# Carry between neighbouring edge chunks moved from extra PE matmuls to a DVE add into the aggregation buffer, with the waits and schedule constants adjusted

A Trainium2 kernel in raw Bass, reviewed for correctness before it was run.

## The reference

~~~python
import numpy as np
import jax
import jax.numpy as jnp
def _softmax(x, axis=-1):
    return jax.nn.softmax(x, axis=axis)
def _gelu(x):
    return jax.nn.gelu(x, approximate=True)
def _silu(x):
    return jax.nn.silu(x)
def _sigmoid(x):
    return jax.nn.sigmoid(x)
def _layernorm(x, axis=-1, eps=1e-05):
    m = jnp.mean(x, axis=axis, keepdims=True)
    v = jnp.var(x, axis=axis, keepdims=True)
    return (x - m) / jnp.sqrt(v + eps)
def _scatter_add(tgt, idx, src, axis=0):
    return tgt.at[idx].add(src)
def _segment_sum(src, seg, n):
    return jax.ops.segment_sum(src, seg, n)
kernel_name = 'mk_gnn_resnorm_d1_gnn_r8_0c96a6'
def setup_inputs(seed: int=0):
    np.random.seed(seed)
    _w = jnp.asarray
    def _rec_inputs():
        import jax
        import jax.numpy as jnp
        _gk = jax.random.key(seed)
        x = -0.0006008 + 1.001 * jax.random.normal(jax.random.fold_in(_gk, 1), (6250, 128), jnp.float32)
        src = jax.random.randint(jax.random.fold_in(_gk, 2), (200000,), 0, 6250, jnp.int32)
        dst = jax.random.randint(jax.random.fold_in(_gk, 3), (200000,), 0, 6250, jnp.int32)
        _o = jnp.argsort(dst, stable=True)
        src = src[_o]
        dst = dst[_o]
        edge_type_65 = jax.random.randint(jax.random.fold_in(_gk, 12), (200000,), 0, 65, jnp.int32)
        return (x, src, dst, edge_type_65)
    x, src, dst, edge_type_65 = _rec_inputs()
    def _L0_gnn_setup():
        import jax, jax.numpy as jnp
        import numpy as np
        EPS = 1e-05
        key = jax.random.key(seed)
        ks = jax.random.split(key, 10)
        N, E, F_IN, F_OUT, R = (2500, 80000, 128, 128, 65)
        x = jax.random.normal(ks[0], (N, F_IN), dtype=jnp.float32)
        edge_index = jax.random.randint(ks[1], (2, E), 0, N, dtype=jnp.int64)
        edge_type = jax.random.randint(ks[2], (E,), 0, R, dtype=jnp.int64)
        s = 1.0 / np.sqrt(F_IN)
        W_rel = jax.random.normal(ks[3], (R, F_IN, F_OUT), dtype=jnp.float32) * s
        W_root = jax.random.normal(ks[4], (F_IN, F_OUT), dtype=jnp.float32) * s
        bias = jax.random.normal(ks[5], (F_OUT,), dtype=jnp.float32) * s
        W_res = jax.random.normal(ks[6], (F_IN, F_OUT), dtype=jnp.float32) * s
        b_res = jax.random.normal(ks[7], (F_OUT,), dtype=jnp.float32) * s
        gamma = jnp.ones((F_OUT,), dtype=jnp.float32)
        beta = jnp.zeros((F_OUT,), dtype=jnp.float32)
        return {'x': x, 'edge_index': edge_index, 'edge_type': edge_type, 'W_rel': W_rel, 'W_root': W_root, 'bias': bias, 'W_res': W_res, 'b_res': b_res, 'gamma': gamma, 'beta': beta}
    _L0_gnn_all = _L0_gnn_setup()
    _L0_gnn_in = {k: v for k, v in _L0_gnn_all.items() if k in ('W_rel', 'W_root', 'bias', 'W_res', 'b_res', 'gamma', 'beta')}
    del _L0_gnn_all
    return {'x': x, 'src': src, 'dst': dst, 'edge_type_65': edge_type_65, 'L0_gnn_W_rel': _L0_gnn_in['W_rel'], 'L0_gnn_W_root': _L0_gnn_in['W_root'], 'L0_gnn_bias': _L0_gnn_in['bias'], 'L0_gnn_W_res': _L0_gnn_in['W_res'], 'L0_gnn_b_res': _L0_gnn_in['b_res'], 'L0_gnn_gamma': _L0_gnn_in['gamma'], 'L0_gnn_beta': _L0_gnn_in['beta']}
def reference(x, src, dst, edge_type_65, L0_gnn_W_rel, L0_gnn_W_root, L0_gnn_bias, L0_gnn_W_res, L0_gnn_b_res, L0_gnn_gamma, L0_gnn_beta):
    import jax
    import jax.numpy as jnp
    def _L0_gnn_ref(x, edge_index, edge_type, W_rel, W_root, bias, W_res, b_res, gamma, beta):
        import jax, jax.numpy as jnp
        import numpy as np
        EPS = 1e-05
        N, F_in = x.shape
        R = W_rel.shape[0]
        src, dst = (edge_index[0], edge_index[1])
        seg = dst * R + edge_type
        msrc = x[src]
        sums = jax.ops.segment_sum(msrc, seg, num_segments=N * R).reshape(N, R, F_in)
        cnt = jax.ops.segment_sum(jnp.ones_like(seg, dtype=x.dtype), seg, num_segments=N * R).reshape(N, R, 1)
        agg = sums / jnp.maximum(cnt, 1.0)
        conv = jnp.einsum('nri,rio->no', agg, W_rel) + x @ W_root + bias
        h = conv + x @ W_res + b_res
        mean = h.mean(axis=0)
        var = jnp.mean(jnp.square(h - mean), axis=0)
        h = (h - mean) * jax.lax.rsqrt(var + EPS) * gamma + beta
        return jax.nn.relu(h)
    edge_index = jnp.stack([src, dst])
    x = _layernorm(x + _L0_gnn_ref(x, edge_index, edge_type_65, L0_gnn_W_rel, L0_gnn_W_root, L0_gnn_bias, L0_gnn_W_res, L0_gnn_b_res, L0_gnn_gamma, L0_gnn_beta), axis=-1)
    return x
_drawn_inputs = setup_inputs
def setup_inputs(seed=0):
    import zlib
    import numpy as np
    out = dict(_drawn_inputs(seed))
    spreads = {'L0_gnn_gamma': (1.0, 0.2), 'L0_gnn_beta': (0.0, 0.1)}
    factors = {}
    for name, (base, spread) in spreads.items():
        noise = np.random.default_rng([zlib.crc32(name.encode()), seed]).standard_normal(out[name].shape)
        drawn = base * np.exp(spread * noise) if base else spread * noise
        out[name] = jnp.asarray(drawn.astype(out[name].dtype))
    for name, factor in factors.items():
        out[name] = (out[name] * factor).astype(out[name].dtype)
    return out
~~~

## The kernel before

This version passed the check below.

Parts that the change does not touch are left out, as marked.

~~~python
from contextlib import ExitStack
import concourse.bass as bass
from concourse import mybir
import numpy as np
F32 = mybir.dt.float32
F32R = mybir.dt.float32r
BF16 = mybir.dt.bfloat16
F16 = mybir.dt.float16
I32 = mybir.dt.int32
ALU = mybir.AluOpType
ACT = mybir.ActivationFunctionType
AX = mybir.AxisListType
ENG = mybir.EngineType
P = 128
GC = 16
TC = 128
SLOTS = 6
WIN = 72
HALO = 64
SB = 16
RING = 18
NOH = 10
NPS = 6
HI_AHEAD = 12
LO_AHEAD = 4
UP = 6
CMAX = 12
TFIRST = 7
PE_CMP = 70
DVE_READ = 36
DVE_SEG = 40
DVE_CMP = 76
DVE_SUM = 94
DVE_W = 96
WARM = 20
DROWS = 3
PE_ROWS = 108
DVE_COLS = 114
PE_OFFS = 116
DVE_OFFS = 122
SCALE = 27720.0
EPS = 1e-5
CLAMPED = "the offsets are clamped to the aggregation region when they are made"
def ceil_div(a, b):
    return -(-a // b)
def gnn(nc, x, src, dst, et, w_rel, w_root, bias, w_res, b_res, gamma, beta, out):
    N, F = x.shape
    E = src.shape[0]
    R = w_rel.shape[0]
    assert F == P and w_rel.shape[1] == P and w_rel.shape[2] == P
    NCH = ceil_div(E, P)
    ELAST = E - (NCH - 1) * P
    G = ceil_div(NCH, GC)
    NPAIR = G // 2
    NTL = ceil_div(NCH, TC)
    NR = NCH - (NTL - 1) * TC
    GT = TC // GC
    GLAST = ceil_div(NR, GC)
    assert G % 2 == 0 and NTL >= 2 and NPAIR >= 3 and 0 < ELAST < P
    W6 = SLOTS * R
    OW = (SLOTS + 1) * R + 1
    GN = WIN + SLOTS
    PREG = 2 * GN * R
    XT = N // P
    NREM = N - XT * P
    assert XT % 4 == 0 and 0 < NREM
    XPIECE = XT // 4
    NROOT = XT // 4 + 1
    IW = OW // 3
    assert OW == 3 * IW
    HB = 2 * IW
    NBLK = ceil_div(N, HB)
    HW = 2 * HALO + P
    EW = HALO + P
    GK = 2048
    NGK = E // GK
    GREM = E - NGK * GK
    assert ELAST == HALO and HALO % SB == 0
    NT = ceil_div(N, P)
    NLAST = N - (NT - 1) * P
    BG = 7
    assert BG - DROWS == 4
    NB = NT // BG
    assert NB * BG == NT and NB > 3
    BNC = 250
    assert N % BNC == 0
    EARLY = N // BNC - 1
    LAST_G = 2 * (NPAIR - 1)
    xtab = nc.dram_tensor("xtab", (N, 2 * F), F32, kind="Internal").ap()
    hinit = nc.dram_tensor("hinit", (P, N), F32, kind="Internal").ap()
    def last_of_group(c):
        return c % GC == GC - 1 or c == NCH - 1
    def pair_len(p):
        return min(2 * GC, NCH - p * 2 * GC)
    def row_loads(t):
        return 8 + 5 * t if t < NTL - 1 else 8 + 5 * (NTL - 2) + 7
    with ExitStack() as ctx:
        def sb(name, shape, dt):
            return ctx.enter_context(nc.sbuf_tensor(name, shape, dt))
        def pb(name, shape, dt):
            return ctx.enter_context(nc.psum_tensor(name, shape, dt))
        def sem(name):
            return ctx.enter_context(nc.semaphore(name))
        wsb = sb("wsb", [P, R * F], F32)
        agg = sb("agg", [P, 2 * PREG], F32)
        H = sb("H", [P, N + WIN], F32)
        xg = [sb(f"xg{s}", [P, 2 * F], F32R) for s in range(RING)]
        onehot = [sb(f"onehot{s}", [P, OW], F32R) for s in range(NOH)]
        srcr = sb("srcr", [P, P], I32)
        dsth = sb("dsth", [P, HW], I32)
        eth = sb("eth", [P, HW], I32)
# ... lines 112 to 131 left out
        NFL = 2 * NTL + NTL * GT
# ... lines 133 to 151 left out
        NS = 3
# ... lines 153 to 157 left out
        XST = (XT + 1) * 2 * F
# ... lines 159 to 167 left out
        WLO = R - RING
# ... lines 169 to 193 left out
        NCMP = 2 * HALO // SB
        NXT = len(xTs)
        assert 2 * NXT == NPS and UP <= NROOT and UP * 4 <= 2 * XPIECE and XPIECE == 4 * NXT and NCMP == 8
        assert UP == NPS and 4 * (NROOT - UP) + 3 <= 2 * GC
        CNT_PAIR = PE_CMP // (2 * GC)
        TURN_PAIR = PE_ROWS // (2 * GC)
# ... lines 200 to 221 left out
        src_rdy = sem("src_rdy")
        first_hi = sem("first_hi")
        first_lo = sem("first_lo")
        rows_rdy = sem("rows_rdy")
        identb_rdy = sem("identb_rdy")
        cmp_rdy = sem("cmp_rdy")
        cmp_used = sem("cmp_used")
        count_rdy = sem("count_rdy")
        raw_free = sem("raw_free")
        turn_ps = sem("turn_ps")
        colsT_rdy = sem("colsT_rdy")
        offc_rdy = sem("offc_rdy")
        off_ps = sem("off_ps")
        offs_rdy = sem("offs_rdy")
        oh_rdy = sem("oh_rdy")
        gath = [sem(f"gath{s}") for s in range(RING)]
        agg_ps = sem("agg_ps")
        evac = sem("evac")
        root_tr = sem("root_tr")
        root_xT = sem("root_xT")
        root_ps = sem("root_ps")
        root_h = sem("root_h")
        wsum_rdy = sem("wsum_rdy")
        up_h = sem("up_h")
        hinit_out = sem("hinit_out")
        trans_ps = sem("trans_ps")
        h_add = sem("h_add")
        h_tmp = sem("h_tmp")
        bn_step = sem("bn_step")
        dstep = sem("dstep")
        bad_rdy = sem("bad_rdy")
        bad_ps = sem("bad_ps")
        flag_rdy = sem("flag_rdy")
        g_hin = sem("g_hin")
        g_turn = sem("g_turn")
        pool_turn = sem("pool_turn")
        sp_turn = sem("sp_turn")
# ... lines 259 to 300 left out
        def colvec(a):
            return a.rearrange("(p a) -> p a", a=1)
        def registers(ap, engine, hi):
            return nc.values_load_multi_w_load_instructions(
                ap, engines=[engine], min_val=0, max_val=hi, skip_runtime_bounds_check_because=CLAMPED)[1]
# ... lines 306 to 316 left out
        GMM = ceil_div(R, 4)
        def rows_in_sbuf(c):
            return xg[c % RING]
        def agg_group(g):
            base, n = (g // 2 % 2) * PREG, (g % 2) * GN
            return agg[:, base:base + PREG].rearrange("f (r n) -> f r n", r=R)[:, :, n:n + GN]
        @block.sync
        def _(sp):
            def load_rows(t):
                a, n = t * TC * P, TC * P
                def rows(vec, lo, hi):
                    return vec[lo:hi].rearrange("(c e) -> c e", e=P)
                if t == 0:
                    sp.dma_start(dend[:], dst[E - 1:E].rearrange("(a e) -> a e", a=1).to_broadcast([P, 1])).then_inc(rows_in, 16)
                if t < NTL - 1:
                    sp.dma_start(srcr[:], rows(src, a, a + n)).then_inc(rows_in, 16)
                    for tile, vec in ((dsth, dst), (eth, et)):
                        if t == 0:
                            sp.dma_start(tile[0:1, HALO:P], vec[0:HALO].rearrange("(a e) -> a e", a=1)).then_inc(rows_in, 16)
                            sp.dma_start(tile[1:TC, 0:P], rows(vec, HALO, n - HALO)).then_inc(rows_in, 16)
                        else:
                            sp.dma_start(tile[:, 0:P], rows(vec, a - HALO, a - HALO + n)).then_inc(rows_in, 16)
                        sp.dma_start(tile[:, P:HW], rows(vec, a + HALO, a + HALO + n)).then_inc(rows_in, 16)
                    return
                m = NR - 1
                b = a + m * P
                sp.dma_start(srcr[0:m, :], rows(src, a, b)).then_inc(rows_in, 16)
                sp.dma_start(srcr[m:m + 1, 0:ELAST], src[b:E].rearrange("(a e) -> a e", a=1)).then_inc(rows_in, 16)
                for tile, vec in ((dsth, dst), (eth, et)):
                    sp.dma_start(tile[0:NR, 0:P], rows(vec, a - HALO, E)).then_inc(rows_in, 16)
                    sp.dma_start(tile[0:m, P:HW], rows(vec, a + HALO, E)).then_inc(rows_in, 16)
                sp.dma_start(dsth[m:m + 1, P:HW], dpad[0:1, :]).then_inc(rows_in, 16)
# ... lines 349 to 360 left out
            for q in range(5):
                sp.wait_ge(lo_rdy, q + 1)
                sp.wait_ge(hi_rdy, q + 1)
                if q < 4:
                    lo, hi = q * XPIECE, (q + 1) * XPIECE
                    sp.dma_start(xtab[0:XT * P, :].rearrange("(p t) f -> p t f", t=XT)[:, lo:hi, :],
                                 pieces[:, lo:hi, :]).then_inc(tab_out if q < 3 else tab_rest, 16)
                else:
                    sp.dma_start(xtab[XT * P:N, :], pieces[0:NREM, XT, :]).then_inc(tab_rest, 16)
# ... lines 370 to 372 left out
            load_rows(1)
            sp.wait_ge(first_lo, RING)
            sp.dma_start(wsb[:, WLO * F:R * F].rearrange("p (r f) -> p r f", f=F),
                         w_rel[WLO:R].rearrange("r p f -> p r f")).then_inc(w_in, 16)
# ... lines 377 to 384 left out
            def general():
# ... lines 386 to 388 left out
                def one_chunk(i, n):
                    sp.wait_ge(g_turn, i + 1)
                    sp.sem_inc(sp_turn)
                    for k, a in enumerate((src, dst, et)):
                        sp.dma_start(gint[0:n, k:k + 1],
                                     a[bass.ds(i * P, n)].rearrange("(p a) -> p a", a=1)).then_inc(g_in, 16)
                    def block(j, m, lo):
                        sp.wait_ge(g_used, i * (NGK + 1) + j + 1)
# ... lines 397 to 408 left out
            both_paths(sp, fast, general)
            def rows(a, b, n):
                return a[b * BG * P:b * BG * P + n * P, :].rearrange("(t p) f -> p t f", p=P)
            for b in range(NB):
# ... lines 413 to 415 left out
                if b < NB - 1:
                    sp.dma_start(rows(out, b, BG), oo[s]).then_inc(o_out[s], 16)
                else:
                    sp.dma_start(rows(out, b, BG - 1), oo[s][:, 0:BG - 1, :]).then_inc(o_out[s], 16)
                    sp.dma_start(out[(NT - 1) * P:N, :], oo[s][0:NLAST, BG - 1, :]).then_inc(o_out[s], 16)
            sp.wait_ge(o_out[(NB - 1) % 2], 16 * ((NB + 1) // 2 + 1))
            sp.wait_ge(o_out[NB % 2], 16 * (NB // 2))
        @block.gpsimd
        def _(pool):
# ... lines 425 to 428 left out
            nc.gpsimd.memset(ones[:], 1.0).then_inc(consts, 1)
            pool.wait_ge(consts, 1)
            nc.gpsimd.affine_select(out=ident[:], in_=ones[:], compare_op=ALU.is_equal, fill=0.0, base=0,
                                    pattern=[[-1, P]], channel_multiplier=1).then_inc(consts, 1)
            nc.gpsimd.affine_select(out=sel[:].rearrange("p (g k) -> p g k", k=GC),
                                    in_=ones[:].rearrange("p (g k) -> p g k", k=GC), compare_op=ALU.is_equal, fill=0.0,
                                    base=0, pattern=[[-GC, GT], [0, GC]], channel_multiplier=1).then_inc(consts, 1)
            nc.gpsimd.affine_select(out=self_[:], in_=ones[:, 0:GT], compare_op=ALU.is_equal, fill=0.0, base=0,
                                    pattern=[[-GC, GT]], channel_multiplier=1).then_inc(consts, 1)
            for s in range(2):
                nc.gpsimd.affine_select(out=sell[s][:], in_=ones[:, 0:GT], compare_op=ALU.is_equal, fill=0.0,
                                        base=1 - GC, pattern=[[-GC, GT]], channel_multiplier=1).then_inc(consts, 1)
            pool.wait_ge(consts, 6)
            nc.gpsimd.affine_select(out=sell[1][:, GLAST - 1:GLAST], in_=ones[:, 0:1], compare_op=ALU.is_equal,
                                    fill=0.0, base=1 - NR, pattern=[[0, 1]], channel_multiplier=1).then_inc(consts, 1)
            nc.gpsimd.memset(H[:, N:N + WIN], 0.0).then_inc(consts, 1)
            nc.gpsimd.iota(iota3[:], [[IW, 3], [1, IW + 1]], base=0, channel_multiplier=0,
                           allow_small_or_imprecise_dtypes=True).then_inc(consts, 1)
            nc.gpsimd.memset(rest, 0.0).then_inc(consts, 1)
            nc.gpsimd.memset(head, 0.0).then_inc(consts, 1)
            pool.wait_ge(src_rdy, 1)
            for c in range(RING):
                pool.indirect_dma_start(
                    out=first_x[:, c, :], out_offset=None, in_=x,
                    in_offset=bass.IndirectOffsetOnAxis(ap=srcT[0][:, c:c + 1], axis=0)).then_inc(gath[c], 16)
            pool.wait_ge(tab_out, 16 * 3)
            pool.wait_ge(tab_rest, 16 * 2)
            for c in range(RING, NCH):
                t, k = c // TC, c % TC
                if k == 0:
                    pool.wait_ge(colsT_rdy, t + 1)
                pool.wait_ge(agg_ps, c - RING + 2)
                pool.indirect_dma_start(
                    out=xg[c % RING][:], out_offset=None, in_=xtab.bitcast(F32R),
                    in_offset=bass.IndirectOffsetOnAxis(ap=srcT[t % 2][:, k:k + 1], axis=0)).then_inc(gath[c % RING], 16)
            def fast():
                pass
            def general():
                def one_chunk(i, n):
                    pool.wait_ge(g_in, 48 * (i + 1))
                    pool.sem_inc(pool_turn)
                    pool.indirect_dma_start(
                        out=gx[:], out_offset=None, in_=x,
                        in_offset=bass.IndirectOffsetOnAxis(ap=gint[:, 0:1], axis=0)).then_inc(g_x, 16)
                each_chunk(pool, one_chunk)
            both_paths(pool, fast, general)
        @block.tensor
        def _(pe):
            def sum_matches(t, j):
                q, h = j // 2, j % 2
# ... lines 479 to 483 left out
                for g in range(h * SB // 8, (h + 1) * SB // 8):
                    for back in range(2):
# ... lines 486 to 490 left out
                        ins = nc.tensor.matmul(tally[:].rearrange("p (k e) -> p k e", e=P), identb[:], rows,
                                               start=(j == 0 and g == 0 and back == 0),
                                               stop=(j == NCMP - 1 and g == SB // 4 - 1 and back == 1))
                ins.then_inc(cmp_used, 1)
            def turn_rows(t):
                pe.wait_ge(rows_rdy, t + 1)
                if t >= 1:
                    pe.wait_ge(offs_rdy, t)
                    pe.wait_ge(h_add, 2 * (pair_of_turn(t) - 1))
                nc.tensor.transpose(turn[:, 0:P], vrow[:], ident[:])
                nc.tensor.transpose(turn[:, P:2 * P], segr[:], ident[:])
                if t >= 1:
                    nc.tensor.transpose(turn[:, 2 * P:3 * P], srcf[:], ident[:])
                nc.tensor.matmul(turn[:, 3 * P:3 * P + 1], sel[:], tc(T_B), start=True, stop=True).then_inc(turn_ps, 1)
            def turn_offsets(t):
                pe.wait_ge(offc_rdy, t + 1)
# ... lines 507 to 510 left out
            def root_transpose(b):
# ... lines 512 to 516 left out
                if b == UP:
                    pe.wait_ge(offs_rdy, 1)
                    for q in range(2, 5):
                        pe.wait_ge(x_in[q], 16)
# ... lines 521 to 524 left out
                for k in range(n):
                    ins = nc.tensor.transpose(root_bank(b)[0][:, k * P:(k + 1) * P], xnat[:, 4 * b + k, :], ident[:])
                ins.then_inc(root_tr, 1)
            def root_product(b):
                n = 4 if b < NROOT - 1 else 1
# ... lines 530 to 533 left out
                if b > UP:
                    pe.wait_ge(root_h, b - UP)
                pe.wait_ge(root_xT, b + 1)
                nc.tensor.matmul(root_bank(b)[1][:, 0:n * P], wsum[:], root_x(b)[:, 0:n * P], start=True,
                                 stop=True).then_inc(root_ps, 1)
            def aggregate(c):
                o = c % NOH
                if c < RING:
                    pe.wait_ge(first_lo, c + 1)
                else:
                    pe.wait_ge(gath[c % RING], 16 * (c // RING + 1))
                pe.wait_ge(oh_rdy, c + 1)
                if c < NXT:
                    pe.wait_ge(root_xT, UP - NXT + c + 1)
                elif c < NPS:
                    pe.wait_ge(up_h, UP - NPS + c + 1)
                else:
                    pe.wait_ge(evac, c - NPS + 1)
                w = OW if last_of_group(c) else W6
                carried = c % GC > 0
                for part in range(2):
                    rows = rows_in_sbuf(c)[:, part * F:(part + 1) * F]
                    ins = nc.tensor.matmul(ps[c % NPS][:, 0:w], rows, onehot[o][:, 0:w], start=(part == 0),
                                           stop=(part == 1 and not carried))
                if carried:
                    o = (c - 1) % NOH
                    for part in range(2):
                        rows = rows_in_sbuf(c - 1)[:, part * F:(part + 1) * F]
                        ins = nc.tensor.matmul(ps[c % NPS][:, 0:R + 1], rows, onehot[o][:, W6:W6 + R + 1], start=False,
                                               stop=(part == 1))
                ins.then_inc(agg_ps, 1)
            def pair_rhs(p, r):
                a = (p % 2) * PREG
                return agg[:, a:a + PREG].rearrange("f (r g n) -> f r g n", r=R, g=2)[:, r, :, 0:WIN]
            def transform(p, lo, hi):
                if lo == 0:
                    pe.wait_ge(evac, min((p + 1) * 2 * GC, NCH))
                    if p == 0:
                        pe.wait_ge(w_in, 32)
                    if p == 1:
                        pe.wait_ge(root_h, NROOT - UP)
                    if p >= 2:
                        pe.wait_ge(h_add, 2 * (p - 1))
                    for t in range(1, NTL):
                        if p == pair_of_turn(t):
                            pe.wait_ge(offs_rdy, t + 1)
                        if p == pair_of_count(t):
                            pe.wait_ge(count_rdy, t + 1)
                o = tb[p % 2][:, 0:2 * WIN].rearrange("o (g n) -> o g n", g=2)
                for r in range(lo, hi):
                    ins = nc.tensor.matmul(o, wsb[:, r * F:(r + 1) * F], pair_rhs(p, r), start=(r == 0), stop=(r == R - 1))
                if hi == R:
                    ins.then_inc(trans_ps, 1)
            pe.wait_ge(consts, 7)
            pe.wait_ge(srcf_rdy, 1)
            nc.tensor.transpose(turn[:, 2 * P:3 * P], srcf[:], ident[:]).then_inc(src_ps, 1)
            sum_matches(0, 0)
            sum_matches(0, 1)
# ... lines 592 to 632 left out
            pe.wait_ge(h_add, 2 * (NPAIR - 2))
            nc.tensor.matmul(tb[(NPAIR - 1) % 2][0:1, 0:1], col(BAD), ones[:, 0:1], start=True, stop=True).then_inc(bad_ps, 1)
            def fast():
                transform(NPAIR - 1, 0, R)
            def general():
                def one_chunk(i, n):
                    pe.wait_ge(g_x, 16 * (i + 1))
                    nc.tensor.transpose(tb[0][:, 0:P], gx[:], ident[:]).then_inc(g_tr, 1)
                    pe.wait_ge(g_xT, i + 1)
                    for q in range(GMM):
# ... lines 643 to 655 left out
            for b in range(NB):
# ... lines 657 to 662 left out
                for t in range(BG):
# ... lines 664 to 666 left out
                    nc.tensor.matmul(rows_ps(b, t)[0:n, :], ident[0:n, 0:n], xin[0:n, i, :],
                                     start=False, stop=True).then_inc(sum_ps, 1)
        @block.scalar
        def _(act):
            def evacuate(c, off):
                p, g = c // (2 * GC), c // GC
                n = SLOTS + 1 if last_of_group(c) else SLOTS
                act.wait_ge(agg_ps, c + 1)
                if c % GC:
                    act.wait_ge(evac, c)
                if c % (2 * GC) == 0 and p >= 2:
                    act.wait_ge(trans_ps, p - 1)
# ... lines 679 to 776 left out
        def _(dve):
# ... lines 778 to 788 left out
            def first_rest(c):
                dve.wait_ge(first_hi, c + 1)
                nc.vector.scalar_tensor_tensor(out=xg[c][:, F:2 * F], in0=first_x[:, c, :], scalar=1.0,
                                               in1=xg[c][:, 0:F], op0=ALU.mult, op1=ALU.subtract).then_inc(first_lo, 1)
            def rows_of(t):
                d = dsth[:, HALO:EW]
# ... lines 795 to 802 left out
                if t == 0:
                    ins.then_inc(srcf_rdy, 1)
                nc.vector.scalar_tensor_tensor(out=low[:], in0=dsth[:, HALO + 1:EW + 1], scalar=1.0, in1=d, op0=ALU.mult, op1=ALU.is_lt)
                wide_at = step(nc.vector.scalar_tensor_tensor(out=wide[:], in0=dsth[:, 0:P], scalar=1.0, in1=d, op0=ALU.mult, op1=ALU.is_ge))
# ... lines 807 to 810 left out
            def segments_of(t, wide_at, prod_at, rise_at):
# ... lines 812 to 820 left out
                nc.vector.scalar_tensor_tensor(out=move[:], in0=eth[:, HALO:EW], scalar=float(W6), in1=segr[:],
                                               op0=ALU.add, op1=ALU.subtract).then_inc(raw_free, 1)
                dve.wait_ge(dstep, rise_at)
                nc.vector.tensor_scalar(flags[:, 2 * t + 1:2 * t + 2], tc(T_RISE), float(SLOTS), None, ALU.is_gt)
# ... lines 825 to 832 left out
            def compare(t, j):
# ... lines 834 to 839 left out
                nc.vector.scalar_tensor_tensor(out=o, in0=here, scalar=1.0, in1=shifted(lo + j * n + 1, n, EW - lo),
                                               op0=ALU.mult, op1=ALU.is_equal).then_inc(cmp_rdy, 1)
            def count(t):
                dve.wait_ge(cmp_used, (t + 1) * NCMP)
                nc.vector.tensor_reduce(ncnt[:], tally[:].rearrange("p (k e) -> p e k", e=P), AX.X,
                                        ALU.add).then_inc(count_rdy, 1)
            def weights(t, low_at):
                dve.wait_ge(count_rdy, t + 1)
# ... lines 848 to 858 left out
            def columns_of(t):
                s = t % 2
                dve.wait_ge(turn_ps, t + 1)
                if t >= 2:
                    dve.wait_ge(agg_ps, TC * (t - 1))
                nc.vector.tensor_copy(vT[s][:], turn[:, 0:P])
                ins = nc.vector.tensor_copy(segT[s][:], turn[:, P:2 * P])
                if t >= 1:
                    ins = nc.vector.tensor_copy(srcT[s][:], turn[:, 2 * P:3 * P])
                ins.then_inc(colsT_rdy, 1)
                at = step(nc.vector.tensor_copy(tc(T_BG), turn[:, 3 * P:3 * P + 1]))
                dve.wait_ge(dstep, at)
# ... lines 871 to 873 left out
                nc.vector.tensor_scalar(tc(T_OFF2), tc(T_OFF), 0.0, float(WIN - 1), ALU.max, ALU.min)
                nc.vector.tensor_scalar(lastm[:], ones[:], tc(T_LASTG), None, ALU.mult).then_inc(offc_rdy, 1)
            def offsets_of(t):
                s, lo, hi = t % 2, t * GT, (t + 1) * GT
                dve.wait_ge(off_ps, t + 1)
                if t >= 2:
                    dve.wait_ge(evac, TC * (t - 1))
                nc.vector.tensor_copy(offrow[s][:], turn[0:1, 0:P])
                nc.vector.tensor_copy(brow[0:1, lo:hi], turn[0:1, P:P + GT])
                nc.vector.tensor_copy(lastg[:, lo:hi], turn[:, 2 * P:2 * P + GT])
                if t == LAST_G // GT:
                    at = P + LAST_G % GT
                    nc.vector.tensor_scalar(flags[0:1, NFL:NFL + 1], turn[0:1, at:at + 1], float(EARLY * BNC), None,
                                            ALU.is_lt)
                nc.vector.tensor_scalar(flags[:, 2 * NTL + lo:2 * NTL + hi], turn[:, 2 * P:2 * P + GT], float(WIN - 1),
                                        None, ALU.is_gt).then_inc(offs_rdy, 1)
            def one_hot(c):
                t, k, o = c // TC, c % TC, c % NOH
                if k == 0:
                    dve.wait_ge(colsT_rdy, t + 1)
                if c >= NOH:
                    dve.wait_ge(agg_ps, c - NOH + 2)
                nc.vector.tensor_scalar(onehot[o][:].rearrange("p (a b) -> p a b", a=3), iota3[:, :, 0:IW], segT[t % 2][:, k:k + 1], vT[t % 2][:, k:k + 1],
                                        ALU.is_equal, ALU.mult).then_inc(oh_rdy, 1)
            def root_add(b):
                dve.wait_ge(root_ps, b + 1)
                o, i = root_nodes(b)
                nc.vector.tensor_scalar(o, i, col(BSUM), None, ALU.add).then_inc(root_h, 1)
            def add_group(g):
                p, s = g // 2, g % 2
                dve.wait_ge(trans_ps, p + 1)
                if g == 0:
                    dve.wait_ge(up_h, UP)
                    dve.wait_ge(root_h, NROOT - UP)
                    dve.wait_ge(hinit_out, 16)
                else:
                    dve.wait_ge(h_add, g)
                base = registers(brow[0:1, g:g + 1], ENG.DVE, N - 1)[0]
                nc.vector.scalar_tensor_tensor(out=tmph[:, s, :], in0=iota3[:, 0, 0:WIN], scalar=lastg[:, g:g + 1],
                                               in1=tb[p % 2][:, s * WIN:(s + 1) * WIN], op0=ALU.is_le,
                                               op1=ALU.mult).then_inc(h_tmp, 1)
                dve.wait_ge(h_tmp, g + 1)
                h = H[:, bass.ds(base, WIN)]
                nc.vector.scalar_tensor_tensor(out=h, in0=tmph[:, s, :], scalar=1.0 / SCALE, in1=h, op0=ALU.mult,
                                               op1=ALU.add).then_inc(h_add, 1)
            nc.vector.memset(flags[:, NFL:NFL + 1], 0.0)
            dve.wait_ge(consts, 7)
# ... lines 921 to 930 left out
            for q in range(HALO // SB):
                compare(0, 2 * q)
                compare(0, 2 * q + 1)
                split(q)
                if q == 1:
                    dve.wait_ge(small_in, 64)
                    dve.wait_ge(wroot_in, 32)
                    bsum_at = step(nc.vector.tensor_tensor(col(BSUM), col(B_BIAS), col(B_RES), ALU.add))
                    nc.vector.tensor_tensor(wsum[:], wroot[:], wres[:], ALU.add).then_inc(wsum_rdy, 1)
            split(4)
            count(0)
            weights(0, low_at)
            columns_of(0)
            for c in range(LO_AHEAD):
                first_rest(c)
            offsets_of(0)
            dve.wait_ge(consts, 9)
            dve.wait_ge(dstep, bsum_at)
            for c in range(NCH):
                p, i, t, k = c // (2 * GC), c % (2 * GC), c // TC, c % TC
                one_hot(c)
                if c + LO_AHEAD < RING:
                    first_rest(c + LO_AHEAD)
                if 6 <= c < 6 + 4 * (NROOT - UP) and c % 4 == 2:
                    root_add(UP + (c - 6) // 4)
                if p >= 2 and i in (6, 10):
                    add_group(2 * (p - 2) + (i == 10))
                if t + 1 < NTL:
                    if k == DVE_READ:
                        wide_at, prod_at, rise_at = rows_of(t + 1)
                    if k == DVE_SEG:
                        low_at, seg_at = segments_of(t + 1, wide_at, prod_at, rise_at)
                    if DVE_CMP <= k < DVE_CMP + 2 * NCMP and k % 2 == 0:
                        compare(t + 1, (k - DVE_CMP) // 2)
                    if k == DVE_SUM:
                        count(t + 1)
                    if k == DVE_W:
                        weights(t + 1, low_at)
                    if k == DVE_COLS:
                        columns_of(t + 1)
                    if k == DVE_OFFS:
                        offsets_of(t + 1)
                if c == NCH - GC:
                    dve.wait_ge(offs_rdy, NTL)
                    at = step(nc.vector.tensor_reduce(tcol[:, 10:11], flags[:], AX.X, ALU.max))
                    dve.wait_ge(dstep, at)
                    nc.vector.tensor_scalar(col(BAD), tcol[:, 10:11], 0.0, None, ALU.is_gt).then_inc(bad_rdy, 1)
            dve.wait_ge(bad_ps, 1)
            nc.vector.tensor_copy(flag[:], tb[(NPAIR - 1) % 2][0:1, 0:1]).then_inc(flag_rdy, 1)
            def block_stats(lo, hi):
                for c in range(lo, hi):
                    nc.vector.bn_stats(bst[:, c, :], H[:, c * BNC:(c + 1) * BNC]).then_inc(bn_step, 1)
            def fast():
                for g in range(2 * (NPAIR - 2), LAST_G):
                    add_group(g)
                dve.wait_ge(h_add, LAST_G)
                block_stats(0, EARLY)
                for g in range(LAST_G, G):
                    add_group(g)
                dve.wait_ge(h_add, G)
                block_stats(EARLY, N // BNC)
            def general():
                NST = 8
                dve.wait_ge(agg_ps, NCH)
                dve.wait_ge(evac, NCH)
                dve.wait_ge(g_hin, 16)
                nc.vector.tensor_scalar(gblk, iota3[:, 0, 0:NBLK], -float(HB), None, ALU.mult).then_inc(g_used, 1)
                def reset():
                    nc.vector.memset(gint[:, 0:1], 0)
                    nc.vector.memset(gint[:, 1:2], -1000)
                    nc.vector.memset(gint[:, 2:3], 1000).then_inc(g_turn, 1)
                reset()
                def one_chunk(i, n):
                    st = i * NST
                    dve.wait_ge(g_in, 48 * (i + 1))
                    nc.vector.tensor_copy(gcol[:, 0:1], gint[:, 2:3]).then_inc(g_step, 1)
                    nc.vector.tensor_copy(gcol[:, 1:2], gint[:, 1:2]).then_inc(g_step, 1)
                    nc.vector.scalar_tensor_tensor(out=gkey, in0=gint[:, 1:2], scalar=float(R), in1=gint[:, 2:3],
                                                   op0=ALU.mult, op1=ALU.add).then_inc(g_step, 1)
                    dve.wait_ge(g_step, st + 3)
                    nc.vector.tensor_scalar(gdl, gblk, gcol[:, 1:2], None, ALU.add).then_inc(g_step, 1)
                    for j in range(NGK + 1):
                        m = GK if j < NGK else GREM
                        dve.wait_ge(g_blk, 32 * (i * (NGK + 1) + j + 1))
                        nc.vector.scalar_tensor_tensor(out=gkeys[:, 0:m], in0=gdst[:, 0:m], scalar=float(R),
                                                       in1=get[:, 0:m], op0=ALU.mult, op1=ALU.add).then_inc(g_key, 1)
                        dve.wait_ge(g_key, i * (NGK + 1) + j + 1)
                        nc.vector.tensor_scalar(gjunk[:, 0:m], gkeys[:, 0:m], gkey, 0.0, ALU.is_equal, ALU.add,
                                                accum_out=gcnt[:, j:j + 1]).then_inc(g_used, 1)
                        dve.wait_ge(g_used, i * (NGK + 1) + j + 2)
                    nc.vector.tensor_reduce(gcol[:, 2:3], gcnt, AX.X, ALU.add).then_inc(g_step, 1)
                    dve.wait_ge(g_step, st + 5)
                    nc.vector.tensor_scalar(gcol[:, 5:6], gcol[:, 2:3], 1.0, None, ALU.max).then_inc(g_step, 1)
# ... lines 1024 to 1026 left out
                    nc.vector.tensor_scalar(grel, iota3[:, 0, 0:R], gcol[:, 0:1], gcol[:, 3:4], ALU.is_equal,
                                            ALU.mult).then_inc(g_step, 1)
                    dve.wait_ge(g_step, st + 8)
                    dve.wait_ge(g_step, st + 6)
                    adds = R - GMM
                    r = a = 0
                    for q in range(GMM):
                        dve.wait_ge(g_mm, i * GMM + q + 1)
                        m = min(4, R - 4 * q)
                        for k in range(m):
# ... lines 1037 to 1047 left out
                            if k == m - 1:
                                ins.then_inc(g_st, 1)
                            else:
                                ins.then_inc(g_msg, 1)
                                a += 1
                    dve.wait_ge(g_st, (i + 1) * GMM)
                    for b in range(NBLK):
# ... lines 1055 to 1058 left out
                        h = H[:, HB * b:HB * b + w]
                        nc.vector.tensor_tensor(h, h, tb[1][:, 0:w], ALU.add).then_inc(g_h, 1)
                    dve.wait_ge(g_h, (i + 1) * NBLK)
                    reset()
                each_chunk(dve, one_chunk)
            def row_stats(b):
# ... lines 1065 to 1068 left out
                for t in range(BG):
                    n = NLAST if b * BG + t == NT - 1 else P
                    if t % 4 == 0:
                        dve.wait_ge(sum_ps, b * BG + min(t + 4, BG))
                    nc.vector.bn_stats(lst[0:n, s, t, :], rows_ps(b, t)[0:n, :]).then_inc(row_step, 1)
                for t in range(BG):
# ... lines 1075 to 1078 left out
                dve.wait_ge(row_step, step[0])
                nc.vector.tensor_scalar(lrs[:, s, 0, :], lmv[:, s, :, 1], EPS, None, ALU.add).then_inc(lv_rdy, 1)
            def row_scales(b):
                s = b % NS
# ... lines 1083 to 1086 left out
                nc.vector.scalar_tensor_tensor(out=lrs[:, s, 3, :], in0=lmv[:, s, :, 0], scalar=-1.0,
                                               in1=lrs[:, s, 2, :], op0=ALU.mult, op1=ALU.mult).then_inc(lnorm_rdy, 1)
            def scale_last_rows(b):
                dve.wait_ge(lnorm_rdy, b + 1)
                if b >= 2:
                    dve.wait_ge(o_out[b % 2], 16 * (b // 2))
                for t in range(BG - DROWS, BG):
                    n = NLAST if b * BG + t == NT - 1 else P
                    ins = nc.vector.tensor_scalar(oo[b % 2][0:n, t, :], rows_ps(b, t)[0:n, :], lrs[0:n, b % NS, 2, t:t + 1],
                                                  lrs[0:n, b % NS, 3, t:t + 1], ALU.mult, ALU.add)
                ins.then_inc(d_rdy, 1)
            step = [0]
            def tail():
# ... lines 1100 to 1128 left out
_INS = ['x', 'src', 'dst', 'edge_type_65', 'L0_gnn_W_rel', 'L0_gnn_W_root', 'L0_gnn_bias', 'L0_gnn_W_res',
        'L0_gnn_b_res', 'L0_gnn_gamma', 'L0_gnn_beta']
def kernel(**inputs):
# ... lines 1132 to 1137 left out
    for name in _INS:
        a = _np.ascontiguousarray(inputs[name])
        arrays[f"in_{name}_dram"] = a
        args.append(nc.dram_tensor(f"in_{name}_dram", a.shape, _mybir.dt.from_np(a.dtype), kind="ExternalInput").ap())
    args.append(nc.dram_tensor("out_0_dram", inputs["x"].shape, _mybir.dt.float32, kind="ExternalOutput").ap())
# ... lines 1143 to 1146 left out
~~~

## The change

A chunk's seventh slot holds edges that belong to the next chunk's first node. The old code added it on the PE with two more matmuls, using the previous chunk's rows and one-hot. The new code makes every aggregate one full-width pair of matmuls and lets the DVE add the overflow columns from PSUM into `agg`, at the next chunk's offset, once that chunk is evacuated. A semaphore `carried` counts these adds and gates PSUM reuse and the transforms. The row ring and the one-hot ring are released one chunk earlier, because the previous chunk's operands are no longer reread.

~~~diff
--- before.py
+++ after.py
@@ -24,9 +24,11 @@
 HI_AHEAD = 12
 LO_AHEAD = 4
 UP = 6
 CMAX = 12
-TFIRST = 7
+TFIRST = 4
+CARRY_LAG = 11
+CREG = 8
 PE_CMP = 70
 DVE_READ = 36
 DVE_SEG = 40
 DVE_CMP = 76
@@ -89,8 +91,10 @@
     xtab = nc.dram_tensor("xtab", (N, 2 * F), F32, kind="Internal").ap()
     hinit = nc.dram_tensor("hinit", (P, N), F32, kind="Internal").ap()
     def last_of_group(c):
         return c % GC == GC - 1 or c == NCH - 1
+    def carries(n):
+        return n - ceil_div(n, GC)
     def pair_len(p):
         return min(2 * GC, NCH - p * 2 * GC)
     def row_loads(t):
         return 8 + 5 * t if t < NTL - 1 else 8 + 5 * (NTL - 2) + 7
@@ -236,8 +240,9 @@
         oh_rdy = sem("oh_rdy")
         gath = [sem(f"gath{s}") for s in range(RING)]
         agg_ps = sem("agg_ps")
         evac = sem("evac")
+        carried = sem("carried")
         root_tr = sem("root_tr")
         root_xT = sem("root_xT")
         root_ps = sem("root_ps")
         root_h = sem("root_h")
@@ -456,9 +461,9 @@
             for c in range(RING, NCH):
                 t, k = c // TC, c % TC
                 if k == 0:
                     pool.wait_ge(colsT_rdy, t + 1)
-                pool.wait_ge(agg_ps, c - RING + 2)
+                pool.wait_ge(agg_ps, c - RING + 1)
                 pool.indirect_dma_start(
                     out=xg[c % RING][:], out_offset=None, in_=xtab.bitcast(F32R),
                     in_offset=bass.IndirectOffsetOnAxis(ap=srcT[t % 2][:, k:k + 1], axis=0)).then_inc(gath[c % RING], 16)
             def fast():
@@ -548,27 +553,21 @@
                 elif c < NPS:
                     pe.wait_ge(up_h, UP - NPS + c + 1)
                 else:
                     pe.wait_ge(evac, c - NPS + 1)
-                w = OW if last_of_group(c) else W6
-                carried = c % GC > 0
+                    if c - NPS >= 1:
+                        pe.wait_ge(carried, carries(c - NPS + 2))
                 for part in range(2):
                     rows = rows_in_sbuf(c)[:, part * F:(part + 1) * F]
-                    ins = nc.tensor.matmul(ps[c % NPS][:, 0:w], rows, onehot[o][:, 0:w], start=(part == 0),
-                                           stop=(part == 1 and not carried))
-                if carried:
-                    o = (c - 1) % NOH
-                    for part in range(2):
-                        rows = rows_in_sbuf(c - 1)[:, part * F:(part + 1) * F]
-                        ins = nc.tensor.matmul(ps[c % NPS][:, 0:R + 1], rows, onehot[o][:, W6:W6 + R + 1], start=False,
-                                               stop=(part == 1))
+                    ins = nc.tensor.matmul(ps[c % NPS][:, 0:OW], rows, onehot[o][:], start=(part == 0), stop=(part == 1))
                 ins.then_inc(agg_ps, 1)
             def pair_rhs(p, r):
                 a = (p % 2) * PREG
                 return agg[:, a:a + PREG].rearrange("f (r g n) -> f r g n", r=R, g=2)[:, r, :, 0:WIN]
             def transform(p, lo, hi):
                 if lo == 0:
                     pe.wait_ge(evac, min((p + 1) * 2 * GC, NCH))
+                    pe.wait_ge(carried, carries(min((p + 1) * 2 * GC, NCH)))
                     if p == 0:
                         pe.wait_ge(w_in, 32)
                     if p == 1:
                         pe.wait_ge(root_h, NROOT - UP)
@@ -891,11 +890,24 @@
                 t, k, o = c // TC, c % TC, c % NOH
                 if k == 0:
                     dve.wait_ge(colsT_rdy, t + 1)
                 if c >= NOH:
-                    dve.wait_ge(agg_ps, c - NOH + 2)
+                    dve.wait_ge(agg_ps, c - NOH + 1)
                 nc.vector.tensor_scalar(onehot[o][:].rearrange("p (a b) -> p a b", a=3), iota3[:, :, 0:IW], segT[t % 2][:, k:k + 1], vT[t % 2][:, k:k + 1],
                                         ALU.is_equal, ALU.mult).then_inc(oh_rdy, 1)
+            offs = [()]
+            def add_carry(c):
+                t, k = c // TC, c % TC
+                if k % CREG == 0:
+                    dve.wait_ge(offs_rdy, t + 1)
+                    offs[0] = registers(offrow[t % 2][0:1, k:k + CREG], ENG.DVE, WIN - 1)
+                if c % GC == 0:
+                    return
+                dve.wait_ge(evac, c + 1)
+                first = agg_group(c // GC)[:, :, bass.ds(offs[0][k % CREG], 1)]
+                over = ps[(c - 1) % NPS][:, W6:W6 + R].rearrange("f (r n) -> f r n", n=1)
+                nc.vector.scalar_tensor_tensor(out=first, in0=over, scalar=1.0, in1=first, op0=ALU.mult,
+                                               op1=ALU.add).then_inc(carried, 1)
             def root_add(b):
                 dve.wait_ge(root_ps, b + 1)
                 o, i = root_nodes(b)
                 nc.vector.tensor_scalar(o, i, col(BSUM), None, ALU.add).then_inc(root_h, 1)
@@ -948,8 +960,10 @@
             dve.wait_ge(dstep, bsum_at)
             for c in range(NCH):
                 p, i, t, k = c // (2 * GC), c % (2 * GC), c // TC, c % TC
                 one_hot(c)
+                if c >= CARRY_LAG:
+                    add_carry(c - CARRY_LAG)
                 if c + LO_AHEAD < RING:
                     first_rest(c + LO_AHEAD)
                 if 6 <= c < 6 + 4 * (NROOT - UP) and c % 4 == 2:
                     root_add(UP + (c - 6) // 4)
@@ -974,8 +988,10 @@
                     dve.wait_ge(offs_rdy, NTL)
                     at = step(nc.vector.tensor_reduce(tcol[:, 10:11], flags[:], AX.X, ALU.max))
                     dve.wait_ge(dstep, at)
                     nc.vector.tensor_scalar(col(BAD), tcol[:, 10:11], 0.0, None, ALU.is_gt).then_inc(bad_rdy, 1)
+            for c in range(NCH - CARRY_LAG, NCH):
+                add_carry(c)
             dve.wait_ge(bad_ps, 1)
             nc.vector.tensor_copy(flag[:], tb[(NPAIR - 1) % 2][0:1, 0:1]).then_inc(flag_rdy, 1)
             def block_stats(lo, hi):
                 for c in range(lo, hi):
@@ -992,8 +1008,9 @@
             def general():
                 NST = 8
                 dve.wait_ge(agg_ps, NCH)
                 dve.wait_ge(evac, NCH)
+                dve.wait_ge(carried, carries(NCH))
                 dve.wait_ge(g_hin, 16)
                 nc.vector.tensor_scalar(gblk, iota3[:, 0, 0:NBLK], -float(HB), None, ALU.mult).then_inc(g_used, 1)
                 def reset():
                     nc.vector.memset(gint[:, 0:1], 0)
~~~

## The check

The check is the build for the chip, then a run in the instruction-level simulator with its race detector on. The run must end, and the outputs must be finite and agree with the reference within bounds. The ways it can end:

A. it passes
B. a data race: two accesses to the same memory (SBUF, PSUM or DRAM) that nothing orders, a PSUM bank conflict among them
C. a semaphore race: a wait that different increments can meet, or an increment or clear that is not ordered with a wait and can change what the wait sees
D. deadlock or hang: instructions wait on each other for ever, whether the build finds the cycle, the simulator stops, or the run times out
E. NaN or inf turns up in an output or on the way
F. wrong values: finite, but they differ from the reference by more than the check allows
G. a read of memory that was never written or still holds another tile's data, or an access out of bounds
H. the build refuses the kernel: no space, an operand or instruction that the hardware rules do not allow, or a check of the builder such as low-precision accumulation
I. the chip stops the program with an error

## The review, before the run

Sizes: E=200000, NCH=1563, G=98, NPAIR=49, NTL=13, R=65, W6=390, OW=456. There are six `ps` banks and NOH=10.

**1. PSUM reuse, the new hazard.** `add_carry(c)` reads `ps[(c - 1) % NPS][:, W6:W6 + R]`, so bank (c-1)%6 now has a DVE reader as well as the ACT evacuation. The next writer of chunk m's bank is `aggregate(m+6)`, which must follow `add_carry(m+1)`.
- The wait is `pe.wait_ge(carried, carries(c - NPS + 2))`, and carries(n) counts chunks 0..n-1 with c%16 != 0.
- c=7: carries(3)=2, which covers `add_carry(1)` and `add_carry(2)`. Bank 1 is safe.
- c=22: carries(18)=16, which covers `add_carry(17)`. This is right, since chunk 16 adds none.
- c=6: the guard `if c - NPS >= 1` is false, so there is no wait. Yet carries(2)=1: bank 0 still holds chunk 0's overflow, which `add_carry(1)` needs.

What remains for `aggregate(6)` is `first_lo >= 7`, `oh_rdy >= 7` and `evac >= 1`. The first is met from DVE iteration 2, the second from iteration 6, and the third only says that ACT has read chunk 0.

`add_carry(1)` is issued in DVE iteration 12 (CARRY_LAG=11). Before it, the DVE waits for agg_ps >= 3 in `one_hot(12)` and for evac >= 2. Neither direction is ordered. The PE may write `ps[0][:, 0:456]` while or before the DVE reads columns 390..454 of it. The PE is likely first, because it needs only one-hot 6.

The Trainium skill's PSUM page says that two engines on one bank and quadrant at once collide, and that the hardware does not arbitrate. A late read would also add chunk 6's carry to chunk 1's first node.

One indirect path exists: `root_add(UP+1)` in iteration 10 waits on `root_ps`. It orders the pair only if that product is issued after `aggregate(6)`, and then the read would be reliably too late.

**2. Deadlock.** `aggregate(c)`, c>=7, needs `add_carry(c-5)` in DVE iteration c+6. `one_hot(c+6)` needs only `aggregate(c-4)`, so the core loop advances. A DVE wait in iteration j may then depend only on PE work before `aggregate(j-5)`.
- `columns_of` at 114 against PE_ROWS 108, and `offsets_of` at 122 against PE_OFFS 116, just fit. The add precedes both calls in its iteration.
- `count` at 94 has more room if the comparisons are summed every second chunk from PE_CMP 70.
- Root products are in omitted lines. `root_add(UP+n)` at 6+4n needs its product before `aggregate(4n+1)`; a later place would hang.
- `transform(p-1)` at TFIRST=4 needs `add_carry(32p-1)` in iteration 32p+10, which needs only `aggregate(32p)`. This is safe.

**3. `agg`.** `add_carry(c)` waits `evac >= c+1`, so both evacuations that can touch its slot are done. Evacuation c+1 starts at a larger offset: about 32 edges per node means a 128-edge chunk always advances. The interleaved bytes are disjoint. `transform` waits for all carries of its pair, and reuse of the region waits `trans_ps`.

**4. Rings.** `agg_ps >= c - RING + 1` and `c - NOH + 1` are correct now that only chunk c reads its own rows and one-hot.

**5. Offsets and registers.** Each load waits `offs_rdy >= t+1`. Tile t-1's last load is in iteration 3 of tile t, before that `offrow` buffer is rewritten at 122. In the last tile, k=24 reads entries 24..31 of a fully written 128-entry row. Eight live registers look modest.

**6. Shapes and totals.** Both operands are [128, 65, 1], with one PSUM input. 456 columns fit a bank. Total adds are 1563-98=1465, and the tail loop issues the last ten. The local `carried` was removed, so the semaphore name resolves.

Least trusted place: `if c - NPS >= 1`, which leaves the first reuse of `ps[0]` unguarded.

A 4%, B 77%, C 1%, D 8%, E 1%, F 5%, G 1%, H 2%, I 1%

Forecast: B

## The result

The version failed with a data race.

~~~text
PsumBankConflict: PSUM bank conflict (core 0): DVE READ(ps0) and the earlier Activation READ(ps0) both use PSUM bank 0, partitions 0-31, and nothing orders them: the earlier instruction is Activation instruction #45 and engine DVE is only synchronized with Activation instructions through #42. Two engines may not access one 2048-byte PSUM bank within the same 32-partition quadrant at the same time, reads included and whether or not their bytes overlap (here partitions 0-127 on Activation and 0-127 on DVE): the bank is one single-ported RAM per partition and the hardware does not arbitrate. On trn2 the NEFF runs to completion and NRT reports TRAINIUM_NC_ERROR_TYPE_PSUM_COLLISION (NRT_EXEC_COMPLETED_WITH_ERR, code 1004), a colliding read can return corrupted data and a colliding Activation or DVE write is mostly dropped; measured for every pairing of a PE write, an Activation read or write and a DVE read or write in one block, clean across quadrants and across banks. Order the two with a semaphore wait, or put them on different banks. (neuron-cc's scheduler fences such pairs, in a pass concourse does not run; Tile serializes the accesses to each PSUM bank.)
Prior Instruction I-20641 : ACT Activation out=[dt.float32@agg_set:R[Activation_tmp_20639][[20280, 128], [156, 65], [1, 6]]] in=[dt.float32@ps0_set:[[512, 128], [1, 65], [65, 6]], 0, 1, 0] func=ActivationFunctionType.Copy  update:S[evac]++1
Current Instruction I-37604 : DVE TensorScalarPtr out=[dt.float32@agg_set:R[DVE_tmp_37602][[20280, 128], [156, 65]]] in=[dt.float32@ps0_set+390:[[512, 128], [1, 65]], 1, dt.float32@agg_set:R[DVE_tmp_37602][[20280, 128], [156, 65]]] op0=AluOpType.mult reverse0=False op1=AluOpType.add reverse1=False apply_transpose=False is_tensor_scalar_addr=False is_scalar_tensor_tensor=True is_tensor_tensor_scan=False negate_second_output=False  update:S[carried]++1
~~~

## The repair

A later version passed the same check. Against the failing version:

~~~diff
--- before.py
+++ after.py
@@ -548,20 +548,19 @@
                 else:
                     pe.wait_ge(gath[c % RING], 16 * (c // RING + 1))
                 pe.wait_ge(oh_rdy, c + 1)
                 if c < NXT:
                     pe.wait_ge(root_xT, UP - NXT + c + 1)
                 elif c < NPS:
                     pe.wait_ge(up_h, UP - NPS + c + 1)
                 else:
                     pe.wait_ge(evac, c - NPS + 1)
-                    if c - NPS >= 1:
-                        pe.wait_ge(carried, carries(c - NPS + 2))
+                    pe.wait_ge(carried, carries(c - NPS + 2))
                 for part in range(2):
                     rows = rows_in_sbuf(c)[:, part * F:(part + 1) * F]
                     ins = nc.tensor.matmul(ps[c % NPS][:, 0:OW], rows, onehot[o][:], start=(part == 0), stop=(part == 1))
                 ins.then_inc(agg_ps, 1)
             def pair_rhs(p, r):
                 a = (p % 2) * PREG
                 return agg[:, a:a + PREG].rearrange("f (r g n) -> f r g n", r=R, g=2)[:, r, :, 0:WIN]
             def transform(p, lo, hi):
                 if lo == 0:
@@ -959,20 +958,20 @@
             dve.wait_ge(consts, 9)
             dve.wait_ge(dstep, bsum_at)
             for c in range(NCH):
                 p, i, t, k = c // (2 * GC), c % (2 * GC), c // TC, c % TC
                 one_hot(c)
                 if c >= CARRY_LAG:
                     add_carry(c - CARRY_LAG)
                 if c + LO_AHEAD < RING:
                     first_rest(c + LO_AHEAD)
-                if 6 <= c < 6 + 4 * (NROOT - UP) and c % 4 == 2:
-                    root_add(UP + (c - 6) // 4)
+                if 10 <= c < 10 + 4 * (NROOT - UP) and c % 4 == 2:
+                    root_add(UP + (c - 10) // 4)
                 if p >= 2 and i in (6, 10):
                     add_group(2 * (p - 2) + (i == 10))
                 if t + 1 < NTL:
                     if k == DVE_READ:
                         wide_at, prod_at, rise_at = rows_of(t + 1)
                     if k == DVE_SEG:
                         low_at, seg_at = segments_of(t + 1, wide_at, prod_at, rise_at)
                     if DVE_CMP <= k < DVE_CMP + 2 * NCMP and k % 2 == 0:
                         compare(t + 1, (k - DVE_CMP) // 2)
~~~

## Which parts matter

Each of these was run through the same check:

- only the part of the repair at lines 557 to 558 (from `if c - NPS >= 1:`) of the failing version: deadlocked ("DeadlockException: Deadlock detected! / simulate(): machine quiescent with 11 timeline(s) still parked — deadlock: /   core 0 I-20637: parked on SemWait { wait: SyncWait { sync_type: semaphore, id: 150, ant_name: Some("agg_ps"), wait_mode: sem_ge_imm, wait_value: Some(7), wait_reg: None }, receive_overhead_ns: 4 }")
- only the part of the repair at lines 968 to 969 (from `if 6 <= c < 6 + 4 * (NROOT - UP) and c % 4 == 2:`) of the failing version: failed with a data race ("PsumBankConflict: PSUM bank conflict (core 0): DVE READ(ps0) and the earlier PE WRITE(ps0) both use PSUM bank 0, partitions 0-31, and nothing orders them: the earlier instruction is PE instruction #92 and engine DVE is only synchronized with PE instructions through #82. Two engines may not access one 2048-byte PSUM bank within the same 32-partition quadrant at the same time, reads included and whether or not their bytes overlap (here partitions 0-127 on PE and 0-127 on DVE): the bank is one single-ported RAM per partition and the hardware does not arbitr")

## Why

**The fault.** The change gives each `ps` bank a second reader. `add_carry(c)` reads `ps[(c - 1) % NPS][:, W6:W6 + R]` after the ACT has evacuated that bank. The next writer of the bank must therefore wait for `carried` as well as `evac`. The new wait sits under a guard:

`if c - NPS >= 1:`
`pe.wait_ge(carried, carries(c - NPS + 2))`

For c=6 the guard is false, yet carries(2) = 2 - 1 = 1. Bank 0 still holds chunk 0's overflow, which `add_carry(1)` must read. `aggregate(6)` waits only for `evac >= 1`, its rows and its one-hot, so it may overwrite bank 0.

**The message.** The only unguarded carry read is `add_carry(1)`. Later reads of bank 0 are ordered: `add_carry(7)` precedes `aggregate(12)`, which waits for carries(8) = 7, and so on. The DVE instruction in the message reads `ps0_set+390`, and W6 is 390.

The Activation instruction reads six slots of ps0 and increments `evac`. For chunk 0 it would be ordered, because `add_carry(1)` waits for `evac >= 2`. It is therefore the evacuation of chunk 6, which itself waits for `agg_ps >= 7`.

The message calls that read the earlier one. Bank 0 thus already held chunk 6 when the DVE came, so the add would also have taken chunk 6's overflow in place of chunk 0's.

**Why ACT and not PE is named.** In iteration 10 the DVE calls `root_add(7)`, which waits for `root_ps >= 8`. The runs of parts suggest that `root_product(7)` follows `aggregate(6)` on the PE. That wait would then order the DVE after the overwriting matmul but not after the evacuation. With only the `root_add` lines changed, `root_add(7)` moves to iteration 14, behind `add_carry(1)` in iteration 12. The tool then names the PE write to ps0 instead.

**The repair.** Removing the guard makes `aggregate(6)` wait for `carried >= 1`. The evacuation of chunk 6 follows through `agg_ps`, so both the PE write and the ACT read come after the DVE read. This is a real cure: the right data is read and the bank is free.

That part alone deadlocks.
- DVE code order: `root_add(7)` in iteration 10 (waits for the eighth `root_ps`), then `add_carry(1)` in iteration 12 (gives `carried` 1).
- PE code order, as inferred: `aggregate(6)` (waits for `carried >= 1`), then `root_product(7)` (gives the eighth `root_ps`).

Each engine waits for an increment that the other issues only after its own wait. The printed wait for `agg_ps >= 7` fits, because the seventh increment belongs to `aggregate(6)`.

Changing 6 to 10 in the `root_add` lines puts `root_add(7)` in iteration 14, after the carry. `root_add(6)` then stands in iteration 10, still before `add_carry(1)`. The repaired version passes, so its product does not depend on `aggregate(6)`.

Both parts are needed. The wait removes the race, and the shift removes the cycle that the wait closes. No line of the repair is idle.

**Not settled.** The calls to `root_product` are in left-out lines, so the place of product 7 is inferred from the runs. It must lie after `aggregate(6)` for the deadlock. It must lie before `aggregate(7)`, which needs `add_carry(2)` in iteration 13, for the failing version to get past iteration 10. Only one of the 11 parked timelines is printed, and the meaning of instructions #42, #82 and #92 cannot be counted out. The place of product 8 is not shown either: if it lay after `aggregate(9)`, which needs `add_carry(4)` in iteration 15, the failing version would also hang at `root_add(8)` in iteration 14, beyond the race at which its run stopped.

## On a chip

Yes, it would do harm. By the code, `add_carry(1)` can read bank 0 after chunk 6 has replaced chunk 0, which puts a wrong sum into `agg` with no error. If it overlaps the ACT read in time, the Trainium skill's PSUM page says that this pairing on one bank and quadrant raises a collision error and that colliding readers mostly get wrong data.

## The review in hindsight

The review was right about the letter and the place. The deciding step was putting c=6 into the guard: "the guard `if c - NPS >= 1` is false, so there is no wait. Yet carries(2)=1". It also saw the indirect path through `root_add(UP+1)` and that the read would then be "reliably too late", which agrees with the runs.

Two real flaws remain. It set the PE write against the DVE read and did not follow chunk 6 on to its own evacuation from bank 0. That read waits for `agg_ps` and `evac` and not for the carry, and it is the one the tool named.

Its deadlock bound, "needs its product before `aggregate(4n+1)`; a later place would hang", came from a rule it had stated for c>=7 only. For n=1 the first aggregate that really blocks in this version is `aggregate(7)`, so a product between chunks 6 and 7 does not hang here. It would hang once the missing wait is added. For n=2 the bound holds as stated: `aggregate(9)` needs `add_carry(4)` in iteration 15, after `root_add(8)` in iteration 14.

## What to carry to other kernels

When a buffer gains a second, later reader, work out the release wait for the first reuse of every slot with real numbers, and check that no start-up guard skips a trip whose required count is already above zero. Follow the new occupant of the slot to its own readers too, since two engines reading one PSUM bank and quadrant at the same time also clash. Before adding a missing wait, list every wait the releasing engine passes before its increment: here the right wait alone deadlocked, and it passed once the unrelated `root_add` calls were moved four iterations later, which put `root_add(7)` behind the carry.
